# A change to a kernel

A Trainium2 kernel in raw Bass. Each change is traced through the code before it is run; then its result is given, and at the end why.

## The inputs

From the reference program:

~~~python
kernel_name = 'mk_flamingo_gated_d4_seqx_r4_6bbbd5'
~~~

The reference program's inputs, by name, type and shape:

~~~text
x: float32 [8, 256, 256]
ctx_1024: float32 [8, 77, 256]
mask_BxSxS2_bf1: bool [8, 256, 77]
g_xattn: float32 [4]
g_ffn: float32 [4]
L0_xattn_Wq: float32 [256, 256]
L0_xattn_bq: float32 [256]
L0_xattn_Wk: float32 [256, 256]
L0_xattn_bk: float32 [256]
L0_xattn_Wv: float32 [256, 256]
L0_xattn_bv: float32 [256]
L0_xattn_Wo: float32 [256, 256]
L0_xattn_bo: float32 [256]
L0_ffn_router_w: float32 [256, 8]
L0_ffn_router_b: float32 [8]
L0_ffn_sw1: float32 [256, 512]
L0_ffn_sb1: float32 [512]
L0_ffn_sw2: float32 [512, 256]
L0_ffn_sb2: float32 [256]
L0_ffn_rw1: float32 [8, 256, 512]
L0_ffn_rb1: float32 [8, 512]
L0_ffn_rw2: float32 [8, 512, 256]
L0_ffn_rb2: float32 [8, 256]
L1_xattn_Wq: float32 [256, 1024]
L1_xattn_Wkv: float32 [256, 2048]
L1_xattn_Wo: float32 [1024, 256]
L1_xattn_null_kv: float32 [2, 64]
L1_xattn_q_scale: float32 [64]
L1_xattn_k_scale: float32 [64]
L1_xattn_ln_in_g: float32 [256]
L1_xattn_ln_in_b: float32 [256]
L1_xattn_ln_ctx_g: float32 [256]
L1_xattn_ln_ctx_b: float32 [256]
L1_xattn_ln_out_g: float32 [256]
L1_xattn_ln_out_b: float32 [256]
L1_ffn_Wr: float32 [256, 8]
L1_ffn_br: float32 [8]
L1_ffn_W1: float32 [8, 256, 1024]
L1_ffn_b1: float32 [8, 1024]
L1_ffn_W2: float32 [8, 1024, 256]
L1_ffn_b2: float32 [8, 256]
L2_xattn_Wq: float32 [256, 1024]
L2_xattn_bq: float32 [1024]
L2_xattn_Wk: float32 [256, 1024]
L2_xattn_bk: float32 [1024]
L2_xattn_Wv: float32 [256, 1024]
L2_xattn_bv: float32 [1024]
L2_xattn_Wo: float32 [1024, 256]
L2_xattn_bo: float32 [256]
L2_ffn_gate_W: float32 [8, 256]
L2_ffn_gate_b: float32 [8]
L2_ffn_wi_W: float32 [1024, 256]
L2_ffn_wi_b: float32 [1024]
L2_ffn_wo_W: float32 [256, 1024]
L2_ffn_wo_b: float32 [256]
L2_ffn_lora_A: float32 [8, 4, 256]
L2_ffn_lora_B: float32 [8, 1024, 4]
L3_xattn_Wq: float32 [256, 256]
L3_xattn_bq: float32 [256]
L3_xattn_Wk: float32 [256, 256]
L3_xattn_bk: float32 [256]
L3_xattn_Wv: float32 [256, 256]
L3_xattn_bv: float32 [256]
L3_xattn_Wo: float32 [256, 256]
L3_xattn_bo: float32 [256]
L3_ffn_gate_w: float32 [8, 256]
L3_ffn_gate_bias: float32 [8]
L3_ffn_w1: float32 [8, 256, 256]
L3_ffn_w3: float32 [8, 256, 256]
L3_ffn_w2: float32 [8, 256, 256]
L3_ffn_sw1: float32 [512, 256]
L3_ffn_sw3: float32 [512, 256]
L3_ffn_sw2: float32 [256, 512]
~~~

## The kernel

This version passes the check below. Parts that the changes do not touch are left out, as marked.

~~~python
from contextlib import ExitStack
import concourse.bass as bass
import numpy as np
from concourse import mybir
# ... lines 5 to 10 stand in the diff
P = 128
NBATCH = 8
SEQ = 256
D = 256
DC = D // P
TOKENS = NBATCH * SEQ
TILES = TOKENS // P
TPB = SEQ // P
CTX = 77
HEADS = 16
GROUP = 4
GROUPS = HEADS // GROUP
EPS = 1e-5
BANK = 512
# ... lines 25 to 30 stand in the diff
ATTN = [
    dict(name="a0", hd=16, keys=CTX, scale=0.25, rope=False, l2norm=False, mask=None),
    dict(name="a1", hd=64, keys=CTX + 1, scale=8.0, rope=False, l2norm=True, mask=None),
    dict(name="a2", hd=64, keys=CTX, scale=0.125, rope=False, l2norm=False, mask="given"),
    dict(name="a3", hd=16, keys=CTX, scale=0.25, rope=True, l2norm=False, mask="window"),
# ... lines 36 to 42 stand in the diff
class Tally:
    def __init__(self, sem, per=0, base=0):
        self.sem, self.per, self.base, self.k, self.i = sem, per, base, 0, 0
    def round(self, i):
        self.i, self.k = i, 0
    def add(self, ins):
        ins.then_inc(self.sem, 1)
# ... lines 50 to 52 left out
class Step:
    def __init__(self, engine, sem, per=0, base=0):
        self.engine, self.t = engine, Tally(sem, per, base)
    def round(self, i):
        self.t.round(i)
    def did(self, ins):
        self.t.add(ins)
    def then(self, ins):
        self.t.add(ins)
        self.engine.wait_ge(self.t.sem, self.t.value())
# ... lines 63 to 66 left out
def build(nc, dram, out, stages):
    with ExitStack() as whole:
        in_use = []
        def sem(name):
# ... lines 71 to 76 left out
        def resident(name, shape, dt=F32):
            return whole.enter_context(nc.sbuf_tensor(name, shape, dt))
        psum = whole.enter_context(nc.psum_tensor("psum", [P, 8, BANK], F32))
        x = resident("residual", [P, TILES, D])
        ident = resident("identity", [P, P])
# ... lines 82 to 88 left out
        stats = resident("stats", [P, TILES, 6])
        mv = resident("mv", [P, TILES, 2])
        var = resident("var", [P, TILES])
        rstd = resident("rstd", [P, TILES])
# ... lines 93 to 98 stand in the diff
                if kind == "a":
                    attention_layer(env, scope, n)
                else:
                    ffn_layer(env, scope, n, following[1] if following[0] == "a" else None)
# ... lines 103 to 111 left out
def setup(env, g_all, first_attention):
    nc, dram, x = env["nc"], env["dram"], env["x"]
    loaded, gates_loaded, made, tanhed = (env["sem"](n) for n in ("loaded", "gates_loaded", "made", "tanhed"))
    with nc.Block() as block:
        @block.sync
        def _(sp):
            sp.dma_start(x[:], dram["x"].rearrange("b (h p) d -> p (b h) d", p=P)).then_inc(loaded, 16)
            sp.dma_start(env["ctxT"][:], dram["ctxT"]).then_inc(loaded, 16)
            sp.dma_start(env["ident"][:], dram["ident"]).then_inc(loaded, 16)
            sp.dma_start(env["rank"][:], dram["rank"]).then_inc(loaded, 16)
            ahead = [] if first_attention is None else context_weight_loads(env, first_attention)
# ... lines 123 to 126 left out
        def _(act):
# ... lines 128 to 132 left out
        def _(pool):
# ... lines 134 to 136 left out
def store(env, out):
    stored = env["sem"]("stored")
    with env["nc"].Block() as block:
        @block.sync
        def _(sp):
            sp.dma_start(out.rearrange("b (h p) d -> p (b h) d", p=P), env["x"][:]).then_inc(stored, 16)
            sp.wait_ge(stored, 16)
def emit_statistics(nc, dve, source, into, stats_done, var_done, rows=P, tiles=TILES):
    stats, mv, var = into["stats"], into["mv"], into["var"]
    for t in range(tiles):
        last = nc.vector.bn_stats(stats[0:rows, t, :], source[0:rows, t, :])
# ... lines 148 to 150 left out
        last = nc.vector.bn_aggr(mv[0:rows, t, :], stats[0:rows, t, :])
    last.then_inc(stats_done, 1)
    dve.wait_ge(stats_done, 2)
    nc.vector.tensor_scalar(var[0:rows, 0:tiles], mv[0:rows, 0:tiles, 1], EPS, None, ALU.add).then_inc(var_done, 1)
def ffn_layer(env, scope, n, following):
    cfg = FFN[n]
# ... lines 157 to 171 stand in the diff
        @block.sync
        def _(sp):
            r_sync(sp)
            e_sync(sp)
            for dst, src in ahead:
                sp.dma_start(dst, src).then_inc(ahead_in, 16)
            if ahead:
                sp.wait_ge(ahead_in, 16 * len(ahead))
        @block.gpsimd
        def _(pool):
# ... lines 182 to 184 left out
        def _(pe):
# ... lines 186 to 189 left out
        def _(act):
# ... lines 191 to 194 left out
        def _(dve):
# ... lines 196 to 198 left out
def route(env, scope, n, t):
    cfg = FFN[n]
    nc, dram, psum, x, ident = env["nc"], env["dram"], env["psum"], env["x"], env["ident"]
    mv, var, rstd, tg, rank = env["mv"], env["var"], env["rstd"], env["tg"], env["rank"]
# ... lines 203 to 236 stand in the diff
    def vector(dve):
        step = Step(dve, sems["chain"])
        emit_statistics(nc, dve, x, env, sems["stats1"], sems["var_done"])
# ... lines 240 to 259 stand in the diff
        if n == 3:
            nc.vector.tensor_copy(logits[:], rt_ps[:, :, 0:E]).then_inc(sems["logits_read"], 1)
        else:
            nc.vector.tensor_tensor(logits[:], rt_ps[:, :, 0:E], rb[:].unsqueeze(1).to_broadcast(wide),
                                    ALU.add).then_inc(sems["logits_read"], 1)
        dve.wait_ge(sems["logits_read"], 1)
        def softmax_rows(dst):
            step.then(nc.vector.tensor_reduce(m1[:], logits[:], AX.X, ALU.max))
            nc.vector.tensor_tensor(a[:], logits[:], over(m1[:]), ALU.subtract).then_inc(sems["shifted"], 1)
# ... lines 269 to 272 left out
        def first_largest(dst, values):
            step.then(nc.vector.tensor_reduce(m1[:], values[:], AX.X, ALU.max))
            step.then(nc.vector.tensor_tensor(dst[:], values[:], over(m1[:]), ALU.is_equal))
            step.then(nc.vector.tensor_tensor(dst[:], dst[:], rank[:], ALU.mult))
            step.then(nc.vector.tensor_reduce(m2[:], dst[:], AX.X, ALU.max))
            step.then(nc.vector.tensor_tensor(dst[:], dst[:], over(m2[:]), ALU.is_equal))
# ... lines 279 to 285 stand in the diff
            return nc.vector.tensor_scalar(gates[:, :, first:NG], rank[:, :, 0:NG - first], 0.0, gate,
                                           ALU.mult, ALU.add)
        if n in (0, 3):
            softmax_rows(c)
# ... lines 290 to 299 left out
        elif n == 1:
# ... lines 301 to 303 left out
            nc.vector.tensor_tensor(a[:], logits[:], over(m1[:]), ALU.subtract).then_inc(sems["shifted"], 1)
# ... lines 305 to 310 left out
        else:
            softmax_rows(c)
            first_largest(oh1, c)
            set_plain_gates(0)
            with_r = [P, TILES, E, cfg["lora"]]
            last = nc.vector.tensor_tensor(
                um[:].rearrange("p t (e r) -> p t e r", r=cfg["lora"]),
# ... lines 318 to 323 stand in the diff
                nc.vector.tensor_tensor(t["ul"][:, k * 512:(k + 1) * 512], ust[:, k % 2, :],
                                        t["uh"][:, k * 512:(k + 1) * 512].bitcast(F32),
                                        ALU.subtract).then_inc(sems["u_staged"], 1)
        for k in range(TILES // 2 if NB else 0):
            dve.wait_ge(sems["bias_mm"], k + 1)
            nc.vector.tensor_tensor(x[:, 2 * k:2 * k + 2, :], x[:, 2 * k:2 * k + 2, :],
                                    psum[:, 6 + k % 2, :].rearrange("p (t d) -> p t d", t=2),
                                    ALU.add).then_inc(sems["bias_added"], 1)
    def scalar(act):
# ... lines 333 to 342 stand in the diff
            act.wait_ge(sems["u_turned"], k + 1)
            if k >= 2:
                act.wait_ge(sems["u_staged"], k - 1)
            nc.scalar.activation(ust[:, k % 2, :], psum[0:32, 4 + k % 2, :], ACT.Copy)
            nc.scalar.activation(t["uh"][:, k * 512:(k + 1) * 512], psum[0:32, 4 + k % 2, :], ACT.Copy).then_inc(
                sems["u_high"], 1)
        for k in range(4 if NB else 0):
            act.wait_ge(sems["gates_turned"], k + 1)
            if k >= 2:
                act.wait_ge(sems["bias_mm"], 2 * (k - 1))
# ... lines 353 to 368 stand in the diff
                for h in range(TPB):
                    for c_ in range(DC):
                        last = nc.tensor.matmul(rt_ps[:, (b_ - 1) * TPB + h, 0:NR],
# ... lines 372 to 378 stand in the diff
    def turn_gates(pe, k):
        if k >= 2:
            pe.wait_ge(sems["gates_copied"], k - 1)
# ... lines 382 to 385 left out
    def add_biases(pe, k):
        pe.wait_ge(sems["gates_copied"], k // 2 + 1)
        if k >= 2:
            pe.wait_ge(sems["bias_added"], k - 1)
# ... lines 390 to 394 left out
    def low_rank_inputs(pe):
        for k in range(4):
            if k >= 2:
                pe.wait_ge(sems["u_high"], k - 1)
            for q in range(4):
                last = nc.tensor.transpose(psum[0:32, 4 + k % 2, q * P:(q + 1) * P], um[:, 4 * k + q, :], ident[:])
# ... lines 401 to 406 stand in the diff
            for k in range(4):
                if k < 3:
                    turn_gates(pe, k + 1)
                add_biases(pe, 2 * k)
                add_biases(pe, 2 * k + 1)
            pe.wait_ge(sems["bias_added"], TILES // 2)
    return sync, gpsimd, tensor, biases, scalar, vector
def experts(env, scope, n, t):
    cfg = FFN[n]
    nc, dram, psum, x = env["nc"], env["dram"], env["psum"], env["x"]
    name, U = cfg["name"], cfg["units"]
    silu = cfg["act"] == "silu"
    HB = UNIT // P
    HC = HB // 2 if silu else HB
    xh, xl, gates = t["xh"], t["xl"], t["gates"]
    func = {"gelu": ACT.Gelu, "relu": ACT.Relu, "silu": ACT.Silu}[cfg["act"]]
    pairs, odd = divmod(U, 2)
    looped = pairs - (0 if odd else 1)
    def sb(nm, shape, dt=F32):
        return scope.enter_context(nc.sbuf_tensor(f"{name}_{nm}_sb", shape, dt))
# ... lines 427 to 436 left out
    b1 = None if silu else sb("b1", [P, U, HB])
# ... lines 438 to 442 left out
    sems = {k: env["sem"](f"{name}x_{k}") for k in (
        "bias_in", "raw_in0", "raw_in1", "split_high", "split", "hidden", "gated", "multiplied",
        "activated", "lowered", "product", "added", "lora_split", "bias_set")}
# ... lines 446 to 450 left out
    hid_ps = [psum[:, m, :] for m in range(HB)]
    y_ps = [psum[:, 4 + q, 0:D] for q in range(4)]
    def run(engine, body):
        if looped:
            with engine.Fori(0, looped) as i:
                body(i, 0, False)
                body(i, 1, False)
        body(looped, 0, bool(odd))
        if not odd:
            body(looped, 1, True)
    def run_ahead(engine, first, second, between=None):
        def body(i, s, last):
            for c in range(CHUNKS):
                if c < CHUNKS - 1:
                    first(i, s, c + 1)
                elif not last:
                    first(i + s, 1 - s, 0)
                second(i, s, c)
# ... lines 469 to 472 left out
    def sync(sp):
        if b1 is not None:
            sp.dma_start(b1[:], dram[f"{name}_b1"]).then_inc(sems["bias_in"], 16)
        if cfg["lora"]:
            sp.dma_start(lb[:], dram[f"{name}_lb"]).then_inc(sems["bias_in"], 16)
        def body(i, s, last):
            u = i * 2 + s
            sp.wait_ge(sems["split"], u * 2 + SPLIT0 - 2)
            sp.dma_start(w1raw[s][:], dram[f"{name}_w1"][u]).then_inc(sems[f"raw_in{s}"], 16)
            sp.dma_start(w2raw[s][:], dram[f"{name}_w2"][u]).then_inc(sems[f"raw_in{s}"], 16)
        run(sp, body)
    def gpsimd(pool):
        pool.sem_inc(sems["split"], SPLIT0)
        if cfg["lora"]:
            pool.wait_ge(sems["bias_in"], 32)
            nc.gpsimd.tensor_copy(lbh[:], lb[:]).then_inc(sems["lora_split"], 1)
            pool.wait_ge(sems["lora_split"], 1)
            nc.gpsimd.tensor_tensor(lbl[:], lb[:], lbh[:].bitcast(F32), ALU.subtract).then_inc(
                sems["lora_split"], 1)
        def body(i, s, last):
            u = i * 2 + s
            pool.wait_ge(sems[f"raw_in{s}"], i * 32 + 32)
            pool.wait_ge(sems["product"], u * 4 * CHUNKS + PROD0 - 4 * CHUNKS)
            nc.gpsimd.tensor_tensor(w1h[s][:], w1raw[s][:], zero.unsqueeze(2).to_broadcast([P, DC, UNIT]),
                                    ALU.add).then_inc(sems["split_high"], 1)
            nc.gpsimd.tensor_tensor(w2h[s][:], w2raw[s][:], zero.unsqueeze(2).to_broadcast([P, HC, D]),
                                    ALU.add).then_inc(sems["split_high"], 1)
            pool.wait_ge(sems["split_high"], u * 2 + 2)
            nc.gpsimd.tensor_tensor(w1l[s][:], w1raw[s][:], w1h[s][:].bitcast(F32),
                                    ALU.subtract).then_inc(sems["split"], 1)
            nc.gpsimd.tensor_tensor(w2l[s][:], w2raw[s][:], w2h[s][:].bitcast(F32),
                                    ALU.subtract).then_inc(sems["split"], 1)
        run(pool, body)
    def tensor(pe, between):
        if cfg["lora"]:
            pe.wait_ge(sems["lora_split"], 2)
        def first(i, s, c):
            u = i * 2 + s
            g = u * CHUNKS + c
            if c == 0:
                pe.wait_ge(sems["split"], u * 2 + 2 + SPLIT0)
            tok = slice(c * CHUNK, (c + 1) * CHUNK)
            for m in range(HB):
                if not silu:
                    pe.wait_ge(sems["activated"], g * HB + m + 1)
                else:
                    pe.wait_ge(sems["gated" if m < HC else "multiplied"], g * HC + m % HC + 1)
                cols = slice(m * P, (m + 1) * P)
                terms = [(w[s][:, k, cols], v[:, k, tok]) for k in range(DC)
                         for w, v in ((w1h, xh), (w1h, xl), (w1l, xh))]
                if cfg["lora"]:
                    terms += [(w[:, u, cols], v[:, tok]) for w, v in
                              ((lbh, t["uh"]), (lbh, t["ul"]), (lbl, t["uh"]))]
                for j, (w, v) in enumerate(terms):
                    last = nc.tensor.matmul(hid_ps[m], w, v, start=(j == 0), stop=(j == len(terms) - 1))
                last.then_inc(sems["hidden"], 1)
        def second(i, s, c):
            g = (i * 2 + s) * CHUNKS + c
            pe.wait_ge(sems["lowered"], g * HC + HC + LOW0)
            for q in range(4):
                pe.wait_ge(sems["added"], g * 4 + q + 1)
                tok = slice(q * P, (q + 1) * P)
                terms = [(v[:, c % 2, k, tok], w[s][:, k, :]) for k in range(HC)
                         for v, w in ((hh, w2h), (hh, w2l), (hl, w2h))]
                for j, (v, w) in enumerate(terms):
                    last = nc.tensor.matmul(y_ps[q], v, w, start=(j == 0), stop=(j == len(terms) - 1))
                last.then_inc(sems["product"], 1)
        run_ahead(pe, first, second, between)
    def scalar(act):
        if b1 is not None:
            act.wait_ge(sems["bias_in"], 16 + 16 * bool(cfg["lora"]))
        def plain(i, s, last):
            u = i * 2 + s
            nc.scalar.activation(b1u[:, s, :], b1[:, u, :], ACT.Copy).then_inc(sems["bias_set"], 1)
            for c in range(CHUNKS):
# ... lines 548 to 551 left out
                for m in range(HB):
                    act.wait_ge(sems["hidden"], g * HB + m + 1)
                    act.wait_ge(sems["lowered"], g * HC + m + 1)
                    bias = b1u[:, s, m:m + 1]
# ... lines 556 to 564 left out
                    act.wait_ge(sems["hidden"], g * HB + m + 1)
                    act.wait_ge(sems["multiplied"], g * HC + m + 1)
                    nc.scalar.activation(s32[:, m, :], hid_ps[m], func).then_inc(sems["gated"], 1)
                for m in range(HC):
                    act.wait_ge(sems["multiplied"], g * HC + m + 1 + HID0)
# ... lines 570 to 572 left out
    def vector(dve):
        def first(i, s, c):
            g = (i * 2 + s) * CHUNKS + c
            if silu:
                for m in range(HC):
                    dve.wait_ge(sems["gated"], g * HC + m + 1 + HID0)
                    dve.wait_ge(sems["hidden"], g * HB + HC + m + 1)
                    dve.wait_ge(sems["lowered"], g * HC + m + 1)
                    nc.vector.tensor_tensor(h32[:, m, :], s32[:, m, :], hid_ps[HC + m], ALU.mult).then_inc(
                        sems["multiplied"], 1)
            for m in range(HC):
                dve.wait_ge(sems["activated"], g * HC + m + 1 + (0 if silu else HID0))
                nc.vector.tensor_tensor(hl[:, c % 2, m, :], h32[:, m, :], hh[:, c % 2, m, :].bitcast(F32),
                                        ALU.subtract).then_inc(sems["lowered"], 1)
        def second(i, s, c):
            u = i * 2 + s
            g = u * CHUNKS + c
            column = (i if cfg["per_expert"] == 2 else u)
            for q in range(4):
                tile = c * 4 + q
                dve.wait_ge(sems["product"], g * 4 + q + 1 + PROD0)
                nc.vector.scalar_tensor_tensor(x[:, tile, :], y_ps[q], gates[:, tile, bass.ds(column, 1)],
                                               x[:, tile, :], ALU.mult, ALU.add).then_inc(sems["added"], 1)
        run_ahead(dve, first, second)
    def tensor_credits(pe):
        pe.sem_inc(sems["product"], PROD0)
    def scalar_credits(act):
        act.sem_inc(sems["gated" if silu else "activated"], HID0)
    def vector_credits(dve):
        dve.sem_inc(sems["lowered"], LOW0)
# ... lines 603 to 608 stand in the diff
    nc = env["nc"]
    name, hd, keys = cfg["name"], cfg["hd"], cfg["keys"]
    inner = HEADS * hd
    NC = inner // P
    per_chunk = P // hd
    def sb(nm, shape, dt=F32):
        return scope.enter_context(nc.sbuf_tensor(f"{name}_{nm}_sb", shape, dt))
# ... lines 616 to 632 left out
def prepare_layer(env, scope, n, t):
    cfg = ATTN[n]
    nc, dram, psum, x, ident = env["nc"], env["dram"], env["psum"], env["x"], env["ident"]
    ctxT, tg, mv, rstd = env["ctxT"], env["tg"], env["mv"], env["rstd"]
# ... lines 637 to 641 left out
    def sb(nm, shape, dt=F32):
        return scope.enter_context(nc.sbuf_tensor(f"{name}_{nm}_sb", shape, dt))
    weights = context_weights(env, n)
    wk, wv = weights["wk"], weights["wv"]
    xn = sb("xn", [P, 2, TPB, D])
# ... lines 647 to 691 left out
    sems = {k: env["sem"](f"{name}k_{k}") for k in (
        "loaded", "later", "chain", "pool_chain", "k_ready", "k_out", "v_ready", "v_out", "gated_row", "shaped",
        "stats", "stats2", "cstats", "var_done", "rstd_done", "cvar_done", "crstd_done", "ctxn_done", "ctx_turned",
        "ctx_out", "squares", "squared", "inverted", "k_normed", "kn_turned", "kn_out", "applied", "x_normed",
        "x_turned", "x_out")}
# ... lines 697 to 704 left out
    with nc.Block() as block:
        @block.sync
        def _(sp):
# ... lines 708 to 713 left out
        def _(pool):
# ... lines 715 to 736 left out
        def _(pe):
# ... lines 738 to 803 left out
        def _(act):
# ... lines 805 to 847 left out
                def take(b):
                    act.wait_ge(sems["k_ready"], b + 1)
                    if b >= 2:
                        act.wait_ge(sems["k_normed"], b - 1)
                    nc.scalar.activation(ktm[b % 2][0:CTX, :, :].rearrange("p h d -> p (h d)").rearrange(
                        "p (a c) -> p a c", a=2), psum[0:CTX, key_banks(b), :], ACT.Copy).then_inc(sems["k_out"], 1)
                    act.wait_ge(sems["k_out"], b + 1)
                    if b:
                        act.wait_ge(sems["squared"], b)
                    nc.scalar.activation(square[:], ktm[b % 2][:], ACT.Square).then_inc(sems["squares"], 1)
# ... lines 858 to 885 left out
                    last = nc.vector.tensor_scalar(ctx[:, b, :], ctx[:, b, :], cs["mv"][0:CTX, b, 0:1],
                                                   crstd[0:CTX, b:b + 1], ALU.subtract, ALU.mult)
# ... lines 888 to 951 left out
def attend(env, scope, n, t):
    cfg = ATTN[n]
    nc, dram, psum, x, ident, tg = env["nc"], env["dram"], env["psum"], env["x"], env["ident"], env["tg"]
# ... lines 955 to 959 left out
    wide = [P, GROUP, keys]
    def sb(nm, shape, dt=F32):
        return scope.enter_context(nc.sbuf_tensor(f"{name}_{nm}_sb", shape, dt))
# ... lines 963 to 991 left out
    sems = {k: env["sem"](f"{name}l_{k}") for k in (
        "loaded", "q_ready", "q_out", "q_done", "sq_ready", "sq_out", "q_inverted", "scored", "s_free",
        "shift", "probs", "turned", "pt_out", "summed", "normed", "att_turned", "y_ready", "left", "chain",
        "stats", "var_done", "rstd_done", "applied", "gained")}
    SCORES, EXPS, TURN, SUMS = 6, 5, 4, 3
    NQ = (2 if rope else 1) * max(1, NC // 2)
# ... lines 998 to 1014 left out
        kind = uses[use - 2][0] if use >= 2 else None
# ... lines 1016 to 1027 left out
    def stream(engine, prepare, slot, step=None):
# ... lines 1029 to 1050 left out
    with nc.Block() as block:
# ... lines 1052 to 1095 left out
            def turn(b, o, g):
                pe.wait_ge(sems["probs"], count(b, o, STEPS, g + 1))
                pe.wait_ge(sems["pt_out"], count(b, o, STEPS, g - 1))
                for h in range(GROUP):
                    last = nc.tensor.transpose(psum[0:keys, 2 + g % 2, h * P:(h + 1) * P],
                                               probs[g % 2][:, h, :], ident[:])
                last.then_inc(sems["turned"], 1)
# ... lines 1103 to 1152 left out
        def _(act):
# ... lines 1154 to 1176 left out
                act.wait_ge(sems["turned"], count(b, o, STEPS, g - 1))
                nc.scalar.activation(probs[g % 2][:], shifted[g % 2][:], ACT.Exp,
                                     scale=cfg["scale"]).then_inc(sems["probs"], 1)
            def turned_out(b, o, g):
                act.wait_ge(sems["turned"], count(b, o, STEPS, g + 1))
# ... lines 1182 to 1195 left out
        if own:
            @block.gpsimd
            def _(pool):
# ... lines 1199 to 1206 left out
        def _(dve):
# ... lines 1208 to 1210 left out
            def soft(b, o, g):
                tile, quad = divmod(g, GROUPS)
                s3 = psum[:, g % 2, 0:GROUP * keys].rearrange("p (h k) -> p h k", k=keys)
                dst, mx = shifted[g % 2], top[g % 2]
# ... lines 1215 to 1219 left out
                if own:
                    ins = nc.vector.tensor_tensor(
                        dst[:], s3, qrn[:, tile, quad * GROUP:(quad + 1) * GROUP].unsqueeze(2).to_broadcast(wide),
                        ALU.mult)
                elif mask == "given":
                    row = t["mask_mul"][:, bass.ds((b + o) * TPB + tile, 1), :].to_broadcast(wide)
                    ins = nc.vector.tensor_tensor(dst[:], s3, row, ALU.mult)
                elif mask == "window":
                    ins = nc.vector.tensor_tensor(dst[:], s3, window[:, tile, :].unsqueeze(1).to_broadcast(wide),
# ... lines 1229 to 1306 left out
                    nc.vector.tensor_scalar(y_all[:, tile, :], y_all[:, tile, :], env["mv"][:, tile, 0:1],
                                            env["rstd"][:, tile:tile + 1], ALU.subtract, ALU.mult).then_inc(
                                                sems["applied"], 1)
# ... lines 1310 to 1317 left out
def _units(w1, w2, b1=None):
# ... lines 1319 to 1322 left out
def layout(inputs):
# ... lines 1324 to 1332 left out
    w1 = [*a["L0_ffn_rw1"], a["L0_ffn_sw1"]]
    w2 = [*a["L0_ffn_rw2"], a["L0_ffn_sw2"]]
# ... lines 1335 to 1349 left out
    w1 = [np.concatenate([p, q]).T for p, q in zip(a["L3_ffn_w1"], a["L3_ffn_w3"])]
    w2 = [w.T for w in a["L3_ffn_w2"]]
# ... lines 1352 to 1375 left out
    null = a["L1_xattn_null_kv"]
    out["a1_null"] = np.ascontiguousarray(np.broadcast_to(null[0], (1, 1, HEADS, 64)))
    out["a1_null_v"] = np.ascontiguousarray(np.broadcast_to(null[1], (1, NBATCH, HEADS, 64)))
    partner = (np.arange(D) // 16) * 16 + (np.arange(D) + 8) % 16
# ... lines 1380 to 1385 stand in the diff
    freq = (1.0 / np.float32(10000.0) ** (np.arange(8, dtype=np.float32) / np.float32(8))).astype(np.float32)
    angle = np.arange(SEQ, dtype=np.float32)[None, :] * freq[f % 8][:, None]
    out["cos"] = np.cos(angle).astype(np.float32)
    out["sin"] = (np.sin(angle) * np.where(f % 16 < 8, -1.0, 1.0)[:, None]).astype(np.float32)
    tok, key = np.arange(SEQ).reshape(TPB, P).T[:, :, None], np.arange(CTX)[None, None]
    hidden = (key > tok) | (key < tok - 128)
# ... lines 1392 to 1395 left out
def kernel(**inputs):
# ... lines 1397 to 1399 left out
    arrays, dram = {}, {}
    for name, v in layout(inputs).items():
        arrays[f"in_{name}"] = v
        dram[name] = nc.dram_tensor(f"in_{name}", v.shape, mybir.dt.from_np(v.dtype), kind="ExternalInput").ap()
# ... lines 1404 to 1406 left out
~~~

## The check

Each version is built for the chip and then run in the instruction-level simulator with its race detector on. The run must end, and the outputs must be finite and agree with the reference within bounds. A version can fail by a data race, a semaphore race, a deadlock, NaN or inf, wrong values, a read of memory that it has not written, or a refusal by the build. The simulator fills memory that was never written with NaN and refuses most reads of bytes that still belong to an earlier tile.

## Change 1, to the kernel above

~~~diff
--- before.py
+++ after.py
@@ -5,6 +5,7 @@
 F32 = mybir.dt.float32
 F32R = mybir.dt.float32r
 U8 = mybir.dt.uint8
+I32 = mybir.dt.int32
 ACT = mybir.ActivationFunctionType
 ALU = mybir.AluOpType
 AX = mybir.AxisListType
@@ -25,6 +26,8 @@
 UNIT = 512
 CHUNK = 512
 CHUNKS = TOKENS // CHUNK
+BLOCK = 256
+BLOCKS = (2 * TOKENS + 8 * (BLOCK - 1)) // BLOCK
 HUGE = 3.0e38
 MASKED = -1.0e30
 L2_FILL = -1.0e9
@@ -36,7 +39,7 @@
 ]
 FFN = [
     dict(name="f0", units=9, per_expert=1, experts=8, gates=9, bias_rows=9, lora=0, act="gelu"),
-    dict(name="f1", units=16, per_expert=2, experts=8, gates=8, bias_rows=8, lora=0, act="relu"),
+    dict(name="f1", routed=True, units=16, per_expert=2, experts=8, gates=8, bias_rows=8, lora=0, act="relu"),
     dict(name="f2", units=2, per_expert=2, experts=8, gates=1, bias_rows=1, lora=4, act="relu"),
     dict(name="f3", units=10, per_expert=1, experts=8, gates=10, bias_rows=0, lora=0, act="silu"),
 ]
@@ -93,6 +96,9 @@
         context_w = resident("context_w", [P, 4 * DC * D * 2])
         env = dict(nc=nc, context_w=context_w, dram=dram, sem=sem, psum=psum, x=x, ident=ident, half=half, zero=zero, half32=half32, ctxT=ctxT, tg=tg,
                    rank=rank, stats=stats, mv=mv, var=var, rstd=rstd)
+        if any(kind == "f" and FFN[n].get("routed") for kind, n in stages):
+            env["sorted_x"] = nc.dram_tensor("sorted_x", (BLOCKS * BLOCK, D), F32, kind="Internal").ap()
+            env["sorted_y"] = nc.dram_tensor("sorted_y", (BLOCKS * BLOCK, D), F32, kind="Internal").ap()
         setup(env, g_all, stages[0][1] if stages[0][0] == "a" else None)
         for (kind, n), following in zip(stages, stages[1:] + [("", 0)]):
             with ExitStack() as scope:
@@ -157,15 +163,20 @@
     nc = env["nc"]
     def sb(name, shape, dt=F32):
         return scope.enter_context(nc.sbuf_tensor(f"{cfg['name']}_{name}", shape, dt))
-    t = dict(
-        xh=sb("xh", [P, DC, TOKENS], F32R), xl=sb("xl", [P, DC, TOKENS], F32R),
-        gates=sb("gates", [P, TILES, cfg["gates"]]),
-    )
+    routed = cfg.get("routed", False)
+    t = dict(gates=sb("gates", [P, TILES, cfg["gates"]]))
+    if routed:
+        t["xn_all"] = sb("xn_all", [P, TILES, D])
+        t["rows"] = sb("rows", [P, 2 * TILES], I32)
+        t["chosen_gates"] = sb("chosen_gates", [P, 2, TILES])
+        t["block_expert"] = sb("block_expert", [P, BLOCKS], I32)
+    else:
+        t["xh"], t["xl"] = sb("xh", [P, DC, TOKENS], F32R), sb("xl", [P, DC, TOKENS], F32R)
     if cfg["lora"]:
         t["uh"] = sb("uh", [32, TOKENS], F32R)
         t["ul"] = sb("ul", [32, TOKENS], F32R)
     r_sync, r_gpsimd, r_tensor, r_biases, r_scalar, r_vector = route(env, scope, n, t)
-    e_sync, e_gpsimd, e_tensor, e_scalar, e_vector, credits = experts(env, scope, n, t)
+    e_sync, e_gpsimd, e_tensor, e_scalar, e_vector, credits = (routed_experts if routed else experts)(env, scope, n, t)
     ahead = [] if following is None else context_weight_loads(env, following)
     ahead_in = env["sem"](f"{cfg['name']}_ahead_in")
     with nc.Block() as block:
@@ -203,34 +214,86 @@
     name, E, NG, NB = cfg["name"], cfg["experts"], cfg["gates"], cfg["bias_rows"]
     NR = E * (1 + cfg["lora"])
     gate = tg[:, 4 + n:5 + n]
-    xh, xl, gates = t["xh"], t["xl"], t["gates"]
+    routed, gates = cfg.get("routed", False), t["gates"]
+    if not routed:
+        xh, xl = t["xh"], t["xl"]
     def sb(nm, shape, dt=F32):
         return scope.enter_context(nc.sbuf_tensor(f"{name}_{nm}_sb", shape, dt))
     wr = sb("wr", [P, DC, NR])
     rb = sb("rb", [P, E])
-    xn = sb("xn", [P, 2, TPB, D])
+    if not routed:
+        xn_ring = sb("xn", [P, 2, TPB, D])
+    xn = lambda b: t["xn_all"][:, b * TPB:(b + 1) * TPB, :] if routed else xn_ring[:, b % 2]
     stage = sb("stage", [P, 2, DC, SEQ])
+    consts = [(wr[:], dram[f"{name}_wr"]), (rb[:], dram[f"{name}_rb"].partition_broadcast(P))]
     logits = sb("logits", [P, TILES, E])
     a, b, c, oh1, oh2 = (sb(nm, [P, TILES, E]) for nm in ("ra", "rexp", "rc", "oh1", "oh2"))
     m1, m2 = sb("m1", [P, TILES]), sb("m2", [P, TILES])
     if NB:
         b2 = sb("b2", [NB, D])
         gT = sb("gT", [NB, 2, 512])
+        consts += [(b2[:], dram[f"{name}_b2"])]
+    if routed:
+        before, ones = sb("before", [P, P]), sb("ones", [P, P])
+        thresholds, up_to = sb("thresholds", [P, E, 8]), sb("up_to", [P, E, E])
+        block_index = sb("block_index", [P, BLOCKS, E])
+        totals, scan, behind = (sb(nm, [P, TILES, E]) for nm in ("totals", "scan", "behind"))
+        spread8 = sb("spread8", [P, E, 8])
+        used, ends, starts = (sb(nm, [P, E]) for nm in ("used", "ends", "starts"))
+        past = sb("past", [P, BLOCKS, E])
+        expert_f, rows_f = sb("expert_f", [P, BLOCKS]), sb("rows_f", [P, 2, TILES])
+        consts += [(before[:], dram["before"]), (ones[:], dram["ones"]), (thresholds[:], dram["thresholds"]),
+                   (up_to[:], dram["up_to"]), (block_index[:], dram["block_index"])]
     if cfg["lora"]:
         um = sb("um", [P, TILES, 32])
         ust = sb("ust", [32, 2, 512])
     sems = {k: env["sem"](f"{name}_{k}") for k in (
         "consts", "stats1", "chain", "var_done", "rstd_done", "normed", "turned", "staged", "high",
         "low", "routed", "logits_read", "shifted", "exped", "gates_done", "gates_turned", "gates_copied", "bias_mm",
-        "bias_added", "u_turned", "u_staged", "u_high")}
+        "bias_added", "u_turned", "u_staged", "u_high", "chosen", "counted", "rows_done", "blocks_done")}
+    t["rows_done"], t["blocks_done"] = sems["rows_done"], sems["blocks_done"]
+    n_consts = 16 * len(consts)
     xT_ps = lambda b: psum[:, 3 * (b % 2), :].rearrange("p (c s) -> p c s", c=DC)
     rt_ps = psum[:, 1:3, :].rearrange("p k (t r) -> p (k t) r", r=64)
     def sync(sp):
-        sp.dma_start(wr[:], dram[f"{name}_wr"]).then_inc(sems["consts"], 16)
-        sp.dma_start(rb[:], dram[f"{name}_rb"].partition_broadcast(P)).then_inc(sems["consts"], 16)
-        if NB:
-            sp.dma_start(b2[:], dram[f"{name}_b2"]).then_inc(sems["consts"], 16)
-        sp.wait_ge(sems["consts"], 32 + 16 * bool(NB))
+        for dst, src in consts:
+            sp.dma_start(dst, src).then_inc(sems["consts"], 16)
+    def find_rows(dve, step):
+        pairs, wide = [P, TILES, E], [P, E, E]
+        dve.wait_ge(sems["counted"], 1)
+        step.then(nc.vector.tensor_copy(totals[:].rearrange("p t e -> p (t e)"),
+                                        psum[:, 3, TILES * E:2 * TILES * E]))
+        have, other, d = totals, scan, 1
+        while d < TILES:
+            step.did(nc.vector.tensor_copy(other[:, 0:d, :], have[:, 0:d, :]))
+            step.then(nc.vector.tensor_tensor(other[:, d:, :], have[:, d:, :], have[:, 0:TILES - d, :], ALU.add))
+            have, other, d = other, (behind if have is totals else have), 2 * d
+        counts = have[:, TILES - 1:TILES, :]
+        step.then(nc.vector.tensor_tensor(spread8[:], counts.rearrange("p o e -> p e o").to_broadcast([P, E, 8]),
+                                          thresholds[:], ALU.is_gt))
+        step.then(nc.vector.tensor_reduce(used[:], spread8[:], AX.X, ALU.add))
+        step.then(nc.vector.tensor_tensor(spread8[:], used[:].unsqueeze(1).to_broadcast(wide), up_to[:], ALU.mult))
+        step.then(nc.vector.tensor_reduce(ends[:], spread8[:], AX.X, ALU.add))
+        step.did(nc.vector.tensor_tensor(starts[:], ends[:], used[:], ALU.subtract))
+        step.then(nc.vector.tensor_tensor(other[:], have[:], totals[:], ALU.subtract))
+        step.then(nc.vector.tensor_tensor(other[:], other[:], psum[:, 3, 0:TILES * E].rearrange(
+            "p (t e) -> p t e", e=E), ALU.add))
+        step.then(nc.vector.scalar_tensor_tensor(other[:], starts[:].unsqueeze(1).to_broadcast(pairs), float(BLOCK),
+                                                 other[:], ALU.mult, ALU.add))
+        first = totals
+        step.then(nc.vector.tensor_tensor(first[:], oh1[:], oh2[:], ALU.subtract))
+        for k, choice in enumerate((first, oh2)):
+            step.then(nc.vector.tensor_tensor(have[:], other[:], choice[:], ALU.mult))
+            step.then(nc.vector.tensor_reduce(rows_f[:, k, :], have[:], AX.X, ALU.add))
+        nc.vector.tensor_copy(t["rows"][:], rows_f[:].rearrange("p k t -> p (k t)")).then_inc(sems["rows_done"], 1)
+        step.then(nc.vector.tensor_tensor(past[:], block_index[:], ends[:].unsqueeze(1).to_broadcast([P, BLOCKS, E]),
+                                          ALU.is_ge))
+        step.then(nc.vector.tensor_reduce(expert_f[:], past[:], AX.X, ALU.add))
+        nc.vector.tensor_scalar(t["block_expert"][:], expert_f[:], float(E - 1), None, ALU.min).then_inc(
+            sems["blocks_done"], 1)
+        for k, choice in enumerate((first, oh2)):
+            step.then(nc.vector.tensor_tensor(have[:], gates[:, :, 0:E], choice[:], ALU.mult))
+            step.then(nc.vector.tensor_reduce(t["chosen_gates"][:, k, :], have[:], AX.X, ALU.add))
     def gpsimd(pool):
         pool.wait_ge(sems["var_done"], 1)
         nc.gpsimd.tensor_tensor(rstd[:], var[:], env["half"][:], ALU.pow).then_inc(sems["rstd_done"], 1)
@@ -240,20 +303,20 @@
         dve.wait_ge(sems["rstd_done"], 1)
         for b_ in range(NBATCH + 1):
             if b_ < NBATCH:
-                if b_ >= 2:
+                if b_ >= 2 and not routed:
                     dve.wait_ge(sems["turned"], b_ - 1)
                 for h in range(TPB):
                     tile = b_ * TPB + h
-                    last = nc.vector.tensor_scalar(xn[:, b_ % 2, h, :], x[:, tile, :], mv[:, tile, 0:1],
+                    last = nc.vector.tensor_scalar(xn(b_)[:, h, :], x[:, tile, :], mv[:, tile, 0:1],
                                                    rstd[:, tile:tile + 1], ALU.subtract, ALU.mult)
                 last.then_inc(sems["normed"], 1)
-            if b_ >= 1:
+            if b_ >= 1 and not routed:
                 dve.wait_ge(sems["high"], b_)
                 where = slice((b_ - 1) * SEQ, b_ * SEQ)
                 nc.vector.tensor_tensor(xl[:, :, where], stage[:, (b_ - 1) % 2], xh[:, :, where].bitcast(F32),
                                         ALU.subtract).then_inc(sems["low"], 1)
         dve.wait_ge(sems["routed"], NBATCH)
-        dve.wait_ge(sems["consts"], 32 + 16 * bool(NB))
+        dve.wait_ge(sems["consts"], n_consts)
         wide = [P, TILES, E]
         def over(v):
             return v.unsqueeze(2).to_broadcast(wide)
@@ -279,7 +342,8 @@
         def second_largest(values, spare):
             step.then(nc.vector.scalar_tensor_tensor(spare[:], oh1[:], -HUGE, values[:], ALU.mult, ALU.add))
             first_largest(oh2, spare)
-            step.then(nc.vector.tensor_tensor(oh1[:], oh1[:], oh2[:], ALU.add))
+            nc.vector.tensor_tensor(oh1[:], oh1[:], oh2[:], ALU.add).then_inc(sems["chosen"], 1)
+            dve.wait_ge(sems["chosen"], 1)
         def set_gates(weights):
             return nc.vector.tensor_scalar(gates[:, :, 0:E], weights[:], gate, None, ALU.mult)
         def set_plain_gates(first):
@@ -318,6 +382,8 @@
                 rt_ps[:, :, E:NR].rearrange("p t (e r) -> p t e r", r=cfg["lora"]),
                 oh1[:].unsqueeze(3).to_broadcast(with_r), ALU.mult)
         last.then_inc(sems["gates_done"], 1)
+        if routed:
+            find_rows(dve, step)
         if cfg["lora"]:
             for k in range(4):
                 dve.wait_ge(sems["u_high"], k + 1)
@@ -333,10 +399,13 @@
         for b_ in range(NBATCH):
             act.wait_ge(sems["turned"], b_ + 1)
             if b_ >= 2:
-                act.wait_ge(sems["low"], b_ - 1)
+                if not routed:
+                    act.wait_ge(sems["low"], b_ - 1)
                 act.wait_ge(sems["routed"], b_ - 1)
             nc.scalar.activation(stage[:, b_ % 2], xT_ps(b_), ACT.Copy).then_inc(sems["staged"], 1)
-            nc.scalar.activation(xh[:, :, b_ * SEQ:(b_ + 1) * SEQ], xT_ps(b_), ACT.Copy).then_inc(sems["high"], 1)
+            if not routed:
+                nc.scalar.activation(xh[:, :, b_ * SEQ:(b_ + 1) * SEQ], xT_ps(b_), ACT.Copy).then_inc(
+                    sems["high"], 1)
         act.wait_ge(sems["shifted"], 1)
         nc.scalar.activation(b[:], a[:], ACT.Exp).then_inc(sems["exped"], 1)
         for k in range(4 if cfg["lora"] else 0):
@@ -353,16 +422,16 @@
             nc.scalar.activation(gT[:, k % 2, :], psum[0:NB, 4 + k % 2, :], ACT.Copy).then_inc(
                 sems["gates_copied"], 1)
     def tensor(pe):
-        pe.wait_ge(sems["consts"], 32 + 16 * bool(NB))
+        pe.wait_ge(sems["consts"], n_consts)
         for b_ in range(NBATCH + 1):
             if b_ < NBATCH:
                 pe.wait_ge(sems["normed"], b_ + 1)
                 if b_ >= 2:
-                    pe.wait_ge(sems["high"], b_ - 1)
+                    pe.wait_ge(sems["staged" if routed else "high"], b_ - 1)
                 for c_ in range(DC):
                     for h in range(TPB):
                         last = nc.tensor.transpose(xT_ps(b_)[:, c_, h * P:(h + 1) * P],
-                                                   xn[:, b_ % 2, h, c_ * P:(c_ + 1) * P], ident[:])
+                                                   xn(b_)[:, h, c_ * P:(c_ + 1) * P], ident[:])
                 last.then_inc(sems["turned"], 1)
             if b_ >= 1:
                 pe.wait_ge(sems["staged"], b_)
@@ -372,7 +441,8 @@
                                                 stage[:, (b_ - 1) % 2, c_, h * P:(h + 1) * P],
                                                 wr[:, c_, :], start=(c_ == 0), stop=(c_ == DC - 1))
                 last.then_inc(sems["routed"], 1)
-        pe.wait_ge(sems["low"], NBATCH)
+        if not routed:
+            pe.wait_ge(sems["low"], NBATCH)
         pe.wait_ge(sems["gates_done" if cfg["lora"] else "logits_read"], 1)
         if cfg["lora"]:
             low_rank_inputs(pe)
@@ -401,6 +471,12 @@
             last.then_inc(sems["u_turned"], 1)
         pe.wait_ge(sems["u_staged"], 4)
     def biases(pe):
+        if routed:
+            pe.wait_ge(sems["chosen"], 1)
+            choice = oh1[:].rearrange("p t e -> p (t e)")
+            nc.tensor.matmul(psum[:, 3, 0:TILES * E], before[:], choice, start=True, stop=True)
+            nc.tensor.matmul(psum[:, 3, TILES * E:2 * TILES * E], ones[:], choice, start=True,
+                             stop=True).then_inc(sems["counted"], 1)
         if NB:
             pe.wait_ge(sems["gates_done"], 1)
             turn_gates(pe, 0)
@@ -603,6 +679,178 @@
         dve.sem_inc(sems["added"], ADD0)
         if silu:
             dve.sem_inc(sems["multiplied"], HID0)
+    return sync, gpsimd, tensor, scalar, vector, (tensor_credits, scalar_credits, vector_credits)
+def routed_experts(env, scope, n, t):
+    cfg = FFN[n]
+    nc, dram, psum, x, ident = env["nc"], env["dram"], env["psum"], env["x"], env["ident"]
+    xs, ys = env["sorted_x"], env["sorted_y"]
+    name, per_expert = cfg["name"], cfg["per_expert"]
+    HB = UNIT // P
+    func = {"gelu": ACT.Gelu, "relu": ACT.Relu}[cfg["act"]]
+    BT = BLOCK // P
+    RING = 8
+    def sb(nm, shape, dt=F32):
+        return scope.enter_context(nc.sbuf_tensor(f"{name}_{nm}_sb", shape, dt))
+    w1 = [sb(f"w1_{k}", [P, DC, UNIT]) for k in range(2 * per_expert)]
+    w2 = [sb(f"w2_{k}", [P, HB, D]) for k in range(2 * per_expert)]
+    b1 = [sb(f"b1_{k}", [P, 1, HB]) for k in range(2 * per_expert)]
+    block_rows = [sb(f"block_rows{s}", [P, BT, D]) for s in range(2)]
+    block_T = [sb(f"block_T{s}", [P, DC, BLOCK]) for s in range(2)]
+    hidden = [sb(f"hidden{s}", [P, HB, BLOCK]) for s in range(2)]
+    result = [sb(f"result{s}", [P, BT, D]) for s in range(2)]
+    gathered = sb("gathered", [P, RING, D])
+    nothing = sb("nothing", [P, 1, D])
+    sems = {k: env["sem"](f"{name}x_{k}") for k in (
+        ["cleared", "clear_in", "scattered", "turned", "turned_out", "hidden_out", "multiplied", "result_out",
+         "combined", "rows_in0", "rows_in1", "stored0", "stored1"]
+        + [f"w_in{k}" for k in range(2 * per_expert)] + [f"gathered{k}" for k in range(RING)])}
+    MULTIPLIED0, HIDDEN0, RESULT0, STORED0 = 2, 2 * HB, 1, 16
+    hid_ps = lambda k: psum[:, 2 * k:2 * k + 2, :].rearrange("p b (m s) -> p (b m) s", s=BLOCK)
+    y_ps = [psum[:, 4 + q, 0:D] for q in range(BT)]
+    turn_ps = lambda s: psum[:, 6 + s, :].rearrange("p (c s) -> p c s", c=DC)
+    def run(engine, body):
+        looped = (BLOCKS - 2) // 2
+        with engine.Fori(0, looped) as i:
+            body(i * 2, i, 0, 2)
+            body(i * 2 + 1, i, 1, 2)
+        for b in range(2 * looped, BLOCKS):
+            body(b, b // 2, b % 2, min(BLOCKS - 1 - b, 2))
+    def sync(sp):
+        sp.wait_ge(sems["cleared"], 1)
+        sp.dma_start(xs.rearrange("(k p) d -> p k d", p=P),
+                     nothing[:].to_broadcast([P, BLOCKS * BT, D])).then_inc(sems["clear_in"], 16)
+        for s in range(2):
+            sp.dma_start(ys[s * BLOCK:s * BLOCK + P, :], nothing[:, 0, :]).then_inc(sems[f"stored{s}"], 16)
+        def rows(b, i, s):
+            sp.dma_start(block_rows[s][:], xs[bass.ds(b * BLOCK, BLOCK), :].rearrange(
+                "(h p) d -> p h d", p=P)).then_inc(sems[f"rows_in{s}"], 16)
+        def weights(b, s):
+            expert = sp.value_load(t["block_expert"][0:1, bass.ds(b, 1)], min_val=0, max_val=cfg["experts"] - 1)
+            for u in range(per_expert):
+                k, unit = s * per_expert + u, expert * per_expert + u
+                sp.dma_start(w1[k][:], dram[f"{name}_w1"][unit]).then_inc(sems[f"w_in{k}"], 16)
+                sp.dma_start(w2[k][:], dram[f"{name}_w2"][unit]).then_inc(sems[f"w_in{k}"], 16)
+                sp.dma_start(b1[k][:], dram[f"{name}_b1"][:, bass.ds(unit, 1), :]).then_inc(sems[f"w_in{k}"], 16)
+        sp.wait_ge(t["blocks_done"], 1)
+        weights(0, 0)
+        weights(1, 1)
+        sp.wait_ge(sems["scattered"], 2 * TILES * 16)
+        rows(0, 0, 0)
+        rows(1, 0, 1)
+        def body(b, i, s, ahead):
+            if ahead == 2:
+                sp.wait_ge(sems["turned"], b + 1)
+                rows(b + 2, i + 1, s)
+            sp.wait_ge(sems["result_out"], b + 1 + RESULT0)
+            sp.dma_start(ys[bass.ds(b * BLOCK, BLOCK), :].rearrange("(h p) d -> p h d", p=P),
+                         result[s][:]).then_inc(sems[f"stored{s}"], 16)
+            if ahead == 2:
+                weights(b + 2, s)
+        run(sp, body)
+    def gpsimd(pool):
+        nc.gpsimd.memset(nothing[:], 0.0).then_inc(sems["cleared"], 1)
+        pool.wait_ge(t["rows_done"], 1)
+        pool.wait_ge(sems["clear_in"], 16)
+        for j in range(2 * TILES):
+            nc.gpsimd.indirect_dma_start(xs, bass.IndirectOffsetOnAxis(ap=t["rows"][:, j:j + 1], axis=0),
+                                         t["xn_all"][:, j % TILES, :], None).then_inc(sems["scattered"], 16)
+        for s in range(2):
+            pool.wait_ge(sems[f"stored{s}"], STORED0 + 16 * len(range(s, BLOCKS, 2)))
+        for j in range(2 * TILES):
+            if j >= RING:
+                pool.wait_ge(sems["combined"], j - RING + 1)
+            col = (j % 2) * TILES + j // 2
+            nc.gpsimd.indirect_dma_start(gathered[:, j % RING, :], None, ys,
+                                         bass.IndirectOffsetOnAxis(ap=t["rows"][:, col:col + 1], axis=0)).then_inc(
+                                             sems[f"gathered{j % RING}"], 16)
+    def tensor(pe, between):
+        between(pe)
+        def turn(b, i, s):
+            pe.wait_ge(sems[f"rows_in{s}"], i * 16 + 16)
+            pe.wait_ge(sems["turned_out"], b + 1)
+            for c in range(DC):
+                for h in range(BT):
+                    last = nc.tensor.transpose(turn_ps(s)[:, c, h * P:(h + 1) * P],
+                                               block_rows[s][:, h, c * P:(c + 1) * P], ident[:])
+            last.then_inc(sems["turned"], 1)
+        def first(b, i, s, u):
+            k, v = s * per_expert + u, b * per_expert + u
+            q = (s * per_expert + u) % 2
+            pe.wait_ge(sems[f"w_in{k}"], i * 48 + 48)
+            if u == 0:
+                pe.wait_ge(sems["turned_out"], b + 1 + 2)
+            pe.wait_ge(sems["hidden_out"], v * HB - 2 * HB + HB + HIDDEN0)
+            for m in range(HB):
+                for c in range(DC):
+                    last = nc.tensor.matmul(hid_ps(q)[:, m, :], w1[k][:, c, m * P:(m + 1) * P], block_T[s][:, c, :],
+                                            start=(c == 0), stop=(c == DC - 1))
+                last.then_inc(hid_ready, 1)
+        def second(b, i, s, u):
+            k, v = s * per_expert + u, b * per_expert + u
+            q = (s * per_expert + u) % 2
+            pe.wait_ge(sems["hidden_out"], v * HB + HB + HIDDEN0)
+            if u == 0:
+                pe.wait_ge(sems["result_out"], b + RESULT0)
+            for h in range(BT):
+                for m in range(HB):
+                    last = nc.tensor.matmul(y_ps[h], hidden[q][:, m, h * P:(h + 1) * P], w2[k][:, m, :],
+                                            start=(u == 0 and m == 0), stop=(u == per_expert - 1 and m == HB - 1))
+            last.then_inc(sems["multiplied"], 1)
+        def body(b, i, s, ahead):
+            for u in range(per_expert):
+                if u + 1 < per_expert:
+                    first(b, i, s, u + 1)
+                elif ahead:
+                    first(b + 1, i + s, 1 - s, 0)
+                second(b, i, s, u)
+            if ahead == 2:
+                turn(b + 2, i + 1, s)
+        turn(0, 0, 0)
+        turn(1, 0, 1)
+        first(0, 0, 0, 0)
+        run(pe, body)
+    hid_ready = env["sem"](f"{name}x_hid_ready")
+    def scalar(act):
+        def take(b, i, s):
+            act.wait_ge(sems["turned"], b + 1)
+            nc.scalar.activation(block_T[s][:], turn_ps(s), ACT.Copy).then_inc(sems["turned_out"], 1)
+        def body(b, i, s, ahead):
+            for u in range(per_expert):
+                k, v = s * per_expert + u, b * per_expert + u
+                q = (s * per_expert + u) % 2
+                act.wait_ge(sems["multiplied"], v * 1 + 1)
+                act.wait_ge(sems[f"w_in{k}"], i * 48 + 48)
+                for m in range(HB):
+                    act.wait_ge(hid_ready, v * HB + m + 1)
+                    nc.scalar.activation(hidden[q][:, m, :], hid_ps(q)[:, m, :], func,
+                                         bias=b1[k][:, 0, m:m + 1]).then_inc(sems["hidden_out"], 1)
+            if ahead == 2:
+                take(b + 2, i + 1, s)
+        take(0, 0, 0)
+        take(1, 0, 1)
+        run(act, body)
+    def vector(dve):
+        def body(b, i, s, ahead):
+            dve.wait_ge(sems["multiplied"], b * per_expert + per_expert + MULTIPLIED0)
+            dve.wait_ge(sems[f"stored{s}"], i * 16 + STORED0)
+            nc.vector.tensor_scalar(result[s][:], psum[:, 4:4 + BT, 0:D], 1.0, None, ALU.mult).then_inc(
+                sems["result_out"], 1)
+        run(dve, body)
+        for j in range(2 * TILES):
+            tile, k = divmod(j, 2)
+            dve.wait_ge(sems[f"gathered{j % RING}"], 16 * (j // RING + 1))
+            if j:
+                dve.wait_ge(sems["combined"], j)
+            nc.vector.scalar_tensor_tensor(x[:, tile, :], gathered[:, j % RING, :],
+                                           t["chosen_gates"][:, k, tile:tile + 1], x[:, tile, :],
+                                           ALU.mult, ALU.add).then_inc(sems["combined"], 1)
+    def tensor_credits(pe):
+        pe.sem_inc(sems["multiplied"], MULTIPLIED0)
+    def scalar_credits(act):
+        act.sem_inc(sems["hidden_out"], HIDDEN0)
+        act.sem_inc(sems["turned_out"], 2)
+    def vector_credits(dve):
+        dve.sem_inc(sems["result_out"], RESULT0)
     return sync, gpsimd, tensor, scalar, vector, (tensor_credits, scalar_credits, vector_credits)
 def attention_layer(env, scope, n):
     cfg = ATTN[n]
@@ -1380,6 +1628,14 @@
     for k in "qk":
         out[f"a3_w{k}r"] = _chunks(a[f"L3_xattn_W{k}"][partner].T)
         out[f"a3_b{k}r"] = np.ascontiguousarray(a[f"L3_xattn_b{k}"][partner].reshape(-1, P).T)
+    k = np.arange(P)
+    out["before"] = (k[:, None] < k[None, :]).astype(np.float32)
+    out["ones"] = np.ones((P, P), np.float32)
+    out["thresholds"] = np.ascontiguousarray(np.broadcast_to((BLOCK * k[:8]).astype(np.float32), (P, 8, 8)))
+    out["up_to"] = np.ascontiguousarray(np.broadcast_to(
+        (k[:8, None] >= k[None, :8]).astype(np.float32), (P, 8, 8)))
+    out["block_index"] = np.ascontiguousarray(np.broadcast_to(
+        k[:BLOCKS, None].astype(np.float32), (P, BLOCKS, 8)))
     f = np.arange(P)
     out["own_rows"] = (f[:, None] // 16 == np.arange(8)[None]).astype(np.float32)
     out["of_head"] = (f[:, None] // 64 == np.arange(2)[None]).astype(np.float32)
~~~

### Trace

1. The hunks, in order.
 - Constants: `I32`, `BLOCK = 256`, `BLOCKS`; `f1` gets `routed=True`.
 - `build`: DRAM `sorted_x` and `sorted_y`.
 - `ffn_layer`: `xn_all`, `rows`, `chosen_gates` and `block_expert` in place of `xh`/`xl`; `routed_experts` is selected.
 - `route`: a `consts` list, new tables, semaphores `chosen`, `counted`, `rows_done`, `blocks_done`; `find_rows`; waits on `low`/`high` dropped when routed; `chosen` in `second_largest`.
 - `biases`: two count matmuls into PSUM bank 3.
 - `routed_experts`: five engine streams, PSUM banks 0-3 (hidden), 4-5 (result), 6-7 (turned).
 - `layout`: five constant tables.

2. Block count. (4096 + 8*255)//256 = 6136//256 = 23. The sum of ceilings of eight counts totalling 4096 is at most 23, so the blocks fit. `looped` = 10 covers b = 0..19; then b = 20 has ahead 2, b = 21 ahead 1, b = 22 ahead 0. The furthest prefetch is block 22, and `sorted_x` has 23*256 rows. One expert gets at most 2048 tokens; thresholds 0..1792 give at most 8 used blocks. The bounds hold.

3. Dropped waits in `route`. `xn_all` has its own slice for each batch, so nothing is overwritten. `stage[b%2]` is rewritten after `routed` >= b-1, when PE has read batch b-2. Transposes into bank 0 or 3 wait for `staged` >= b-1, after ACT read batch b-2. The `xh` copy is gone, so `staged` covers every ACT read. Closed.

4. Bank 3 counts. The last user is batch 7's transpose, read by ACT before `staged` = 8, which PE awaits. `before` goes to columns 0:128 and `ones` to 128:256. The second `start` clears flags, not data, and neither accumulates further. `counted` follows the second matmul, and DVE reads only then. `oh1` is written before `chosen`. Do lines 301-310 call `second_largest` for n == 1? They are left out; nothing printed contradicts it.

5. `find_rows` scan. d=1 writes `scan` from `totals`; d=2 writes `behind`; d=4 writes `scan`; d=8 writes `behind`. At the end `have` is `behind`, `other` is `scan`, and `totals` survives for the exclusive prefix. `ends` uses e >= e', a running sum. The row is start*256 + earlier tiles + earlier partitions, as `before` has k < p. `first` overwrites `totals` after its last read. `step.then` waits between dependent steps. Arithmetic is exact in fp32. Closed.

6. Clear, scatter, load. `nothing` is filled, then `cleared`, then SP clears all 46 slabs of `xs`; Pool waits for `clear_in` 16 and `rows_done`. All 32 scatters must land (512) before `rows(0)`. Their row indices are distinct, so their bytes do not meet, although no wait separates them; a detector that took each scatter as writing all of `xs` could object, which the printed code does not settle.

7. `stored{s}`. The initial writes to `ys` rows 0:128 and 256:384 give the credit of 16. DVE waits for `i*16 + STORED0`, so block 0's store follows the initial write through `result_out`. At the end Pool waits for 16+192 on s=0 (12 blocks) and 16+176 on s=1 (11 blocks), all the increments there are. Each later increment is issued behind an earlier wait.

8. Weights. Three DMAs give 48 per block. `weights(b+2, s)` is issued after `result_out` >= b+2, meaning block b is evacuated; by then PE and ACT have both passed their `w_in` waits and read the set. SP reads `block_expert` after `blocks_done`. Closed.

9. Credits and progress. `turn(0)` and `turn(1)` need `turned_out` 1 and 2, and 2 are credited. `first` for v=0 needs `hidden_out` 4, v=1 needs 8 (credit 8), v=2 needs 12, after ACT consumed v=0. ACT for v needs `multiplied` v+1 (credit 2), so `hidden[q]` is rewritten after `second` of v-2. `second` for b needs `result_out` b+1. In the middle, b=10, u=0, v=20: `first` needs 84, which is 76 real increments, v = 0..18 done. At b=22 nothing is prefetched. No cycle appears.

10. Does ACT share a bank with PE inside `hid_ps`? The view is `psum[:, 2 * k:2 * k + 2, :].rearrange("p b (m s) -> p (b m) s", s=BLOCK)`. A bank holds 512 fp32 and s is 256, so m=0 and m=1 both lie in bank 2q, and m=2 and m=3 in bank 2q+1. The removed path for `f1` had one bank for each m: `psum[:, m, :]`.

11. Run v=0, q=0. PE waits once for `hidden_out` >= 4, then loops over m. After two matmuls for m=0, `last.then_inc(hid_ready, 1)` makes it 1; PE goes straight on to m=1, writing bank 0 columns 256:512. ACT waits for `multiplied` >= 1 (credited), `w_in0` >= 48 (PE passed that too) and `hid_ready` >= 0*4+0+1 = 1. It then reads bank 0 columns 0:256, all 128 partitions. Nothing makes PE pause before m=1, and nothing makes ACT wait for `hid_ready` 2. The same pair meets at m=2 and m=3 in bank 1, and for every odd v.

12. Is this a conflict when the bytes are disjoint? The Trainium skill's PSUM page says that a TensorE write and a ScalarE read in one bank and quadrant raise PSUM_COLLISION even at disjoint columns, and that the hardware does not arbitrate. Both operands cover all four quadrants. The overlap is likely at v=0, since ACT has only this to wait for.

13. Remaining places. Result banks 4-5 are read after `multiplied` b*2+4, when both `second` calls are done, and rewritten after `result_out`. Bank 7 is turned while ACT may read bank 6, which differ. Bank 3's reads precede `blocks_done`, hence the weights and `first` for u=1. `gathered` slots are reused after `combined`, and the additions to x are chained. These close.

14. Values, progress and bounds trace well. The fault met is the unordered same-bank access between the m=1 matmuls and ACT's read of m=0, present from the first block. The forecast is a PSUM bank conflict, counted as a data race; the remaining doubt is whether the detector judges by bank or by bytes.

Verdict before the run: it fails with a data race (chance of passing: 17 in 100).

### Result

The version failed with a data race.

~~~text
PsumBankConflict: PSUM bank conflict (core 0): Activation READ(psum) and the earlier PE WRITE(psum) both use PSUM bank 0, partitions 0-31, and nothing orders them: the earlier instruction is PE instruction #4854 and engine Activation is only synchronized with PE instructions through #4852.
Prior Instruction I-6394 :  PE Matmult out=[dt.float32@psum_set+256:[[4096, 128], [1, 256]]] in=[dt.float32@f1_block_T0_sb_set+256:[[512, 128], [1, 256]], dt.float32@f1_w1_0_sb_set+640:[[1024, 128], [1, 128]]] start_tensor_calc=False stop_tensor_calc=True tile_size=(128, 128) tile_position=(0, 0)  update:S[f1x_hid_ready]++1
Current Instruction I-6739 : ACT Activation wait:S[f1x_hid_ready]>=R[Activation_tmp_6736] out=[dt.float32@f1_hidden0_sb_set:[[1024, 128], [1, 256]]] in=[dt.float32@psum_set:[[4096, 128], [1, 256]], dt.float32@f1_b1_0_sb_set:[[4, 128], [1, 1]], 1, 0] func=ActivationFunctionType.Relu  update:S[f1x_hidden_out]++1
~~~

## Trying a fix

Steps 10 to 12 found it: PE #4854 is the m=1 matmul (`psum_set+256`), Activation reads m=0 (`psum_set`), both in bank 0, synchronized only through #4852. The `hid_ready` wait must count both halves of the bank, for m=2 and m=3 alike.

~~~diff
--- before.py
+++ after.py
@@ -822,5 +822,5 @@
                 act.wait_ge(sems[f"w_in{k}"], i * 48 + 48)
                 for m in range(HB):
-                    act.wait_ge(hid_ready, v * HB + m + 1)
+                    act.wait_ge(hid_ready, v * HB + m - m % 2 + 2)
                     nc.scalar.activation(hidden[q][:, m, :], hid_ps(q)[:, m, :], func,
                                          bias=b1[k][:, 0, m:m + 1]).then_inc(sems["hidden_out"], 1)
~~~

The waits become 2, 2, 4, 4 past `v * HB`, so ACT enters a bank only after PE's last matmul there. PE returns to that bank only after all four `hidden_out` of v-2. No deadlock is expected, since PE does not pause between the values of m and the largest count stays 4. The main doubt is a later fault that the first one hid, above all the scatters into `xs`, which no wait separates. Chance of passing: 77 in 100.

The patched version passed the check.

The run passed, so the longer wait closes the conflict at every pair of m, and the feared fault in the scatters did not show; the patched version was not run on a chip. The patch cures the fault and keeps the whole change. It gives up only ACT's start on the first half of a bank while PE fills the second. PE could instead increment `hid_ready` once for each bank, with ACT's counts changed to match.

## Why change 1 failed

The rule that decides the case is in the message and on the Trainium skill's PSUM page: two engines need an order by bank and quadrant, and the page reports collisions and wrong reads even at disjoint columns. Before the change, `experts` gave each m its own bank with `psum[:, m, :]`, so a wait for each m was enough. A chip would be harmed when the accesses overlap.

The trace in hindsight. The forecast was right. Steps 10 and 11 decided it, and step 12 supplied the rule. Step 4 left open whether the left-out n == 1 branch calls `second_largest`, and step 6 whether a detector would object to the 32 scatters; the patched version's pass shows that neither fails this check. The doubt in step 14, bank or bytes, is settled: the message judges by bank and partitions. The trace named no second fault, and the run of the patched version showed none.

To carry over. When a change packs two matmul outputs into the same quadrants of one 2 KiB PSUM bank, check that every write there is ordered before or after another engine's read, not only the writes to the columns being read. Either the reader waits for the later write, or the later write waits for the reader.
